# A change to a kernel

A Trainium2 kernel in raw Bass. Each change is traced through the code before it is run; then its result is given, and at the end why.

## The inputs

From the reference program:

~~~python
kernel_name = 'mk_xattn_seq_d4_seqx_r8_168a00'
~~~

The reference program's inputs, by name, type and shape:

~~~text
x: float32 [4, 256, 128]
ctx_1024: float32 [4, 256, 128]
pos_BxS2: int32 [4, 256]
L0_xattn_Wq: float32 [128, 128]
L0_xattn_bq: float32 [128]
L0_xattn_Wk: float32 [128, 128]
L0_xattn_Wv: float32 [128, 128]
L0_xattn_bv: float32 [128]
L0_xattn_Wo: float32 [128, 128]
L0_xattn_bo: float32 [128]
L1_xattn_attn_qkv_w: float32 [128, 384]
L1_xattn_attn_qkv_b: float32 [384]
L1_xattn_attn_proj_w: float32 [128, 128]
L1_xattn_attn_proj_b: float32 [128]
L1_xattn_crs_qkv_w: float32 [128, 384]
L1_xattn_crs_qkv_b: float32 [384]
L1_xattn_crs_proj_w: float32 [128, 128]
L1_xattn_crs_proj_b: float32 [128]
L1_xattn_mlp_fc1_w: float32 [128, 512]
L1_xattn_mlp_fc1_b: float32 [512]
L1_xattn_mlp_fc2_w: float32 [512, 128]
L1_xattn_mlp_fc2_b: float32 [128]
L1_xattn_ada_w: float32 [128, 1152]
L1_xattn_ada_b: float32 [1152]
L2_xattn_W_qkv: float32 [384, 128]
L2_xattn_b_qkv: float32 [384]
L2_xattn_W_o: float32 [128, 128]
L2_xattn_b_o: float32 [128]
L2_xattn_ln_gamma: float32 [128]
L2_xattn_ln_beta: float32 [128]
L3_xattn_Wq: float32 [128, 128]
L3_xattn_bq: float32 [128]
L3_xattn_Wk: float32 [128, 128]
L3_xattn_bk: float32 [128]
L3_xattn_Wv: float32 [128, 128]
L3_xattn_bv: float32 [128]
L3_xattn_Wo: float32 [128, 128]
L3_xattn_bo: float32 [128]
L3_xattn_ln_gamma: float32 [128]
L3_xattn_ln_beta: float32 [128]
~~~

## The kernel

This version passes the check below. Parts that the changes do not touch are left out, as marked.

~~~python
from contextlib import ExitStack
import numpy as np
import concourse.bass as bass
import concourse.mybir as mybir
F32 = mybir.dt.float32
BF16 = mybir.dt.bfloat16
I32 = mybir.dt.int32
ALU = mybir.AluOpType
ACT = mybir.ActivationFunctionType
AX = mybir.AxisListType
B, T, D = 4, 256, 128
H, DH = 16, 8
P = 128
NT = T // P
PAIRS = H // 2
SCALE = float(DH) ** -0.5
PHASES = 5
UNITS = PHASES * B
MAX_POS = 512
POS_CHUNKS = MAX_POS // P
PARTS = 3
SLOTS = ((0, 2), (1, 1), (2, 0), (0, 1), (1, 0), (0, 0))
SLOT_ROWS = 2 * DH
MAX_ROW = SLOT_ROWS * len(SLOTS)
MAX_ROWS = 4
SCORE_ROWS = MAX_ROW + MAX_ROWS
STACK_BUFS = 3
BANK = 512
CHUNK = BANK
SMALL_BUFS, MAX_BUFS, SCORE_BUFS = 2, 2, 3
PROB_BUFS = 8
SPLIT_ON_DVE = (("k", 1), ("k", 2))
W_NAMES = ["q0", "q0r", "k0", "k0r", "v0", "o0",
# ... lines 34 to 37 left out
W_AT = {n: i for i, n in enumerate(W_NAMES)}
W_GROUPS = (("q0", "o0"), ("q1", "fc2d"), ("ada0", "ada8"), ("q3", "o4"))
V_NAMES = (["bq0", "bq0r", "bv0", "bq1", "bk1", "bv1", "bq2", "bk2", "bv2", "bq3", "bk3", "bv3",
            "bq4", "bk4", "bv4", "g4", "b4"] + [f"fc1_{i}" for i in range(4)] + [f"ada_{i}" for i in range(9)])
V_AT = {n: i for i, n in enumerate(V_NAMES)}
R_NAMES = ["bo0", "bo1", "bo2", "bfc2", "bo3", "g3", "b3", "bo4", "gate1", "gate2", "gate3"]
R_AT = {n: i for i, n in enumerate(R_NAMES)}
C_IDENT, C_IOTA = 0, P
C_COLS = P + POS_CHUNKS
ROPE_ROWS = PARTS * DH
ROPE_COLS = POS_CHUNKS * ROPE_ROWS + 2 * D
def halves(phase):
    return phase in (1, 2)
def n_banks(u):
    return PAIRS if halves(u // B) else 2 * PAIRS
def n_chunks(u):
    return PAIRS if halves(u // B) else H
def group_of_chunk(n):
    u = 0
    while n >= n_chunks(u):
        n -= n_chunks(u)
        u += 1
    return u, n * 4 // n_chunks(u)
def splitter(kind, u):
    return "dve" if (kind, u // B) in SPLIT_ON_DVE or u < 1 else "pool"
OFF_PE = {"rstd": None, "norm": None, "stack_max": None, "split_q": "pool", "split_k": "pool", "gate_bias": "pool",
          "stack_q": "dma", "stack_k": "dma"}
class Plan:
    def __init__(self):
        self.steps, self.done, self.count = [], {}, {"small": 0, "max": 0, "score": 0}
        self.free = dict(pe=0, act=0, dve=0, pool=0, dma=0)
        self.warm_at = 0
    def run(self, engine, after, cost):
        self.free[engine] = max(self.free[engine], after) + cost
        return self.free[engine]
    def waits(self, st):
        kind, u = (st[1], st[2]) if st[0] == "small" else st[:2]
        phase = u // B
        need = []
        if kind in ("split_q", "split_k"):
            return [("part", kind[-1], u)]
        if kind == "gate_bias":
            return [("gate", u)]
        if kind == "stack_max":
            return [("max_t", u)]
        if kind in ("stack_q", "stack_k"):
            return [("split" + kind[5:], u, kind == "stack_k")]
        if st[0] == "small" and self.count["small"] >= SMALL_BUFS:
            need.append(("bank", "small", self.count["small"] - SMALL_BUFS))
        if kind == "max":
# ... lines 88 to 115 left out
        elif kind in ("q", "k", "v"):
# ... lines 117 to 129 left out
            need.append(("onehot", u))
        elif kind == "rope":
            need.append(("pick", u // 2))
        elif kind == "gamma":
            need.append(("quant_abs",))
        elif kind in ("mod", "gate"):
            need.append(("silu",))
        elif kind == "unstack":
            need += [("raw", u)] + [("heads_t", u - 1)] * (u > 0)
        elif kind == "heads_t":
            need += [("unstack", u)] + [("out_proj", u - 1)] * (u > 0)
        elif kind == "out_proj":
            need.append(("heads_t", u))
# ... lines 143 to 158 left out
        elif kind in ("fc1_lo", "fc1_hi"):
            need.append(("norm_t", u))
        elif kind == "fc2":
            need.append(("fc1_hi", u))
        elif kind == "x_t":
            need.append(("mlp_added", u))
        return need
    def start(self, st):
        engine = OFF_PE.get(st[0], "pe")
        if engine == "pool" and st[0] != "gate_bias" and splitter(st[0][-1], st[1]) == "dve":
            engine = None
        t = self.free.get(engine, 0)
        for name in self.waits(st):
            if name not in self.done:
                return None
            t = max(t, self.done[name])
        return t
    def append(self, st, t):
        kind, u = (st[1], st[2]) if st[0] == "small" else st[:2]
        phase = u // B
        done, run = self.done, self.run
# ... lines 180 to 192 left out
        if kind in ("split_q", "split_k"):
            on = splitter(kind[-1], u)
            done[kind, u, st[2]] = run(on, t, 2200 if on == "pool" else 1100)
            return
        if kind == "gate_bias":
            done[kind, u] = run("pool", t, 1050)
            return
        if kind == "stack_max":
            done["placed", "max", u] = run("dma", t, 650) + 2000
            return
        if kind in ("stack_q", "stack_k"):
            done["placed", kind[-1], u] = run("dma", t, 6 * 650) + 2000
            return
# ... lines 206 to 213 left out
        if st[0] in self.count:
# ... lines 215 to 228 left out
            if st[2] == 3:
                done["raw", u] = run("act", t, 480) + 180
        elif kind in ("q", "k"):
            if phase == 0:
                t = run("dve", t, 720)
                full = run("dve", t, 400)
                part = run("act", full, 650)
            else:
                t = part = run("act", t, 720 if kind == "q" else 1080)
            done["part", kind, u] = part
            done[kind, u] = t
        elif kind == "v":
            done["v", u] = t = run("act", t, 350) + 100
# ... lines 242 to 253 left out
        elif kind == "fc2":
            t = run("dve", t, 350)
            done["mlp_added", u] = run("dve", t, 350) + 150
        elif kind in ("gate", "mod", "gamma"):
            t = run("dve", t, 400)
            done[kind, u] = t
            if kind == "gamma":
                done["quant",] = run("dve", t, 5000)
        else:
            cost = {"heads_t": 370, "norm_t": 450, "x_t": 300, "fc1_lo": 1400, "fc1_hi": 1400, "rope": 480, "pick": 480}[kind]
            done[kind, u] = t = run("act", t, cost) + 150
        if st[0] in self.count:
            done["bank", st[0], n] = t
def make_schedule():
    units = range(UNITS)
    streams = [
# ... lines 270 to 277 left out
        [("small", k, u) for u in units for k in ("k", "q", "v")],
        [("max", u, i) for u in units for i in range(n_banks(u))],
        [("value", u, k) for u in units for k in range(4)],
        [("score", u, c) for u in units for c in range(n_chunks(u))],
        [("small", *s) for i in range(B // 2) for s in (("pick", i), ("rope", 2 * i), ("rope", 2 * i + 1))],
        [("small", "mod", 0)] + [("small", "gate", i) for i in range(2 * B)] + [("small", "gamma", 0)],
        [("gate_bias", i, 0) for i in range(2 * B)],
    ]
    plan = Plan()
    plan.done.update({("onehot", 0): 7000, ("onehot", 1): 10000, ("silu",): 12000, ("loads",): 20000, ("quant_abs",): 30000,
                      ("loads0",): 9500})
    at = [0] * len(streams)
    while True:
        ready = []
        for rank, (stream, i) in enumerate(zip(streams, at)):
            if i < len(stream):
                t = plan.start(stream[i])
# ... lines 295 to 304 left out
def build(nc, a):
# ... lines 306 to 308 left out
    for st in steps:
        assert st not in order, st
        order[st] = seen.get(st[0], 0)
        seen[st[0]] = order[st] + 1
    def no(*step):
        return order[step]
    with ExitStack() as ctx:
        def sb(name, shape, dt=F32):
            return ctx.enter_context(nc.sbuf_tensor(name, shape, dt))
        def sem(name):
            return ctx.enter_context(nc.semaphore(name))
        w = sb("w", [P, len(W_NAMES), D])
        vec = sb("vec", [P, len(V_NAMES)])
# ... lines 322 to 326 left out
        pos_i = sb("pos_i", [P, B * T], I32)
        pos_f = sb("pos_f", [P, B * T])
        pos_neg = sb("pos_neg", [P, B * T])
        onehot = sb("onehot", [P, POS_CHUNKS, B * T], BF16)
        rope_table = sb("rope_table", [P, ROPE_COLS], BF16)
# ... lines 332 to 334 left out
        src_t = sb("src_t", [P, B, T])
        ctx_t = sb("ctx_t", [P, B, T])
        silu = sb("silu", [P, 4, 2 * B])
        silu_rep = sb("silu_rep", [P, 2 * B, P])
        mods = sb("mods", [P, 6, 2 * B])
        gates = sb("gates", [P, 2 * B, 3, D])
        gate_bias = sb("gate_bias", [P, 2 * B, 3, D])
        quant = sb("quant", [P, 4, D])
        quant2 = sb("quant2", [P, 4, D])
        quant_s = sb("quant_s", [P, 3, 4])
        q_f = sb("q_f", [P, 2, 2, T])
        rope_a = sb("rope_a", [P, T])
        rope_b = sb("rope_b", [P, T])
        split_r = sb("split_r", [P, 2, 2, T])
        q_parts = sb("q_parts", [P, 2, PARTS, T], BF16)
# ... lines 350 to 372 left out
        ps_max = [ctx.enter_context(nc.psum_tensor(f"ps_max{i}", [P, BANK], F32)) for i in range(MAX_BUFS)]
        ps_score = [ctx.enter_context(nc.psum_tensor(f"ps_score{i}", [P, BANK], F32)) for i in range(SCORE_BUFS)]
        ps_heads = ctx.enter_context(nc.psum_tensor("ps_heads", [P, BANK], F32))
        ps_smalls = [ctx.enter_context(nc.psum_tensor(f"ps_small{i}", [P, BANK], F32)) for i in range(SMALL_BUFS)]
        const_loaded = sem("const_loaded")
        w_loaded = [sem(f"w_loaded{i}") for i in range(len(W_GROUPS))]
        ctx_loaded = sem("ctx_loaded")
        src_loaded = sem("src_loaded")
        x_loaded = sem("x_loaded")
        vec_loaded = sem("vec_loaded")
        rows_loaded = sem("rows_loaded")
        pos_loaded = sem("pos_loaded")
        q_placed = [sem(f"q_placed{i}") for i in range(STACK_BUFS)]
        k_placed = [sem(f"k_placed{i}") for i in range(STACK_BUFS)]
        max_placed = [sem(f"max_placed{i}") for i in range(STACK_BUFS)]
        out_stored = sem("out_stored")
        k_cleared = sem("k_cleared")
        v_cleared = sem("v_cleared")
        ones_set = sem("ones_set")
        dve_const = sem("dve_const")
        rope_loaded = sem("rope_loaded")
        onehot_ready = sem("onehot_ready")
        silu_exp = sem("silu_exp")
        silu_ready = sem("silu_ready")
        quant_abs = sem("quant_abs")
        quant_ready = sem("quant_ready")
        gate_bias_ready = sem("gate_bias_ready")
        small_ready = sem("small_ready")
        small_used = [sem(f"small_used{i}") for i in range(SMALL_BUFS)]
        max_scored = sem("max_scored")
        max_taken = sem("max_taken")
        max_split = sem("max_split")
# ... lines 405 to 422 left out
        def W(name, n=1):
            return w[:, W_AT[name]:W_AT[name] + n, :].rearrange("p a b -> p (a b)")
        def V(name):
            return vec[:, V_AT[name]:V_AT[name] + 1]
        def row2(name):
            return rows[:, R_AT[name]:R_AT[name] + 1, :].broadcast_to([P, NT, D])
        def chunks_until(u):
            return sum(n_chunks(v) for v in range(u + 1))
        def banks_until(u):
            return no("max", u, n_banks(u) - 1) + 1
        def used(n):
            return small_used[n % SMALL_BUFS], n // SMALL_BUFS + 1
        def operands(kind, u):
            if kind in ("q", "k", "v") and u >= B and (kind == "q" or halves(u // B)):
                return [("x_t" if (u - B) // B == 2 else "norm_t", u - B)]
            return {"rope": [("pick", u // 2)], "heads_t": [("unstack", u)], "out_proj": [("heads_t", u)], "fc1_lo": [("norm_t", u)],
                    "fc2": [("fc1_lo", u), ("fc1_hi", u)]}.get(kind, [])
        def until(seq, u):
            return seq[u % STACK_BUFS], u // STACK_BUFS + 1
        def kv_source(u):
            return src_t if halves(u // B) else ctx_t
        def keys_tile(phase, s):
            return s if phase == 1 else 1 - s
        def part_views(kind, u):
            if kind == "q":
                return [(slice(0, P), [q_parts[:, u % 2, j, :] for j in range(PARTS)])]
            return [(slice(64 * par, 64 * par + 64), [k_parts[64 * par:64 * par + 64, u % 2, j, par, :] for j in range(PARTS)])
                    for par in range(2)]
        def turn(kind, u):
            other = "k" if kind == "q" else "q"
            return 1 if no("small", kind, u) < no("small", other, u) else 2
        def split_done(kind, u):
            return (q_split[u % 2], u // 2 + 1) if kind == "q" else (k_split[u % 2], 2 * (u // 2 + 1))
        def split(engine, ops, link, kind, u, half):
            which = 0 if kind == "q" else 1
            if half == 0:
                if u // B:
                    engine.wait_ge(*used(no("small", kind, u)))
                else:
                    engine.wait_ge(first_part, 2 * u + turn(kind, u))
                if u >= 2:
                    s_, n_ = until(q_placed if kind == "q" else k_placed, u - 2)
                    engine.wait_ge(s_, 16 * len(SLOTS) * n_)
            lines, part = part_views(kind, u)[half]
            full, rest = q_f[lines, u % 2, which, :], split_r[lines, u % 2, which, :]
            link(ops.tensor_tensor(rest, full, part[0], ALU.subtract))
            link(ops.tensor_tensor(part[1], full, part[0], ALU.subtract))
            done = split_done(kind, u)
            ops.tensor_tensor(part[2], rest, part[1], ALU.subtract).then_inc(done[0], 1)
            engine.wait_ge(done[0], done[1] - (kind == "k" and half == 0))
        def new_x(u):
            if u // B in (0, 4):
                return used(no("small", "out_proj", u))
            return x_updated, u - B + 1
        @block.sync
        def _(sp):
            def load_w(g):
                lo, hi = W_AT[W_GROUPS[g][0]], W_AT[W_GROUPS[g][1]] + 1
                sp.dma_start(w[:, lo:hi, :], a["w"][:, lo * D:hi * D].rearrange("p (a b) -> p a b", b=D)
                             ).then_inc(w_loaded[g], 16)
            sp.dma_start(const[:, :], a["const"]).then_inc(const_loaded, 16)
            load_w(0)
            sp.dma_start(src_t[:, :, :], a["x_t"].rearrange("b c t -> c b t")).then_inc(src_loaded, 16)
            sp.dma_start(x[:, :, :, :].rearrange("p b n c -> p (b n) c"),
                         a["x"].rearrange("b (n p) c -> p (b n) c", p=P)).then_inc(x_loaded, 16)
            load_w(2)
            load_w(1)
            load_w(3)
            for st in steps:
                if st[0] in ("stack_q", "stack_k"):
                    kind, u = st[0][-1], st[1]
                    buf = u % STACK_BUFS
                    if u >= STACK_BUFS:
                        sp.wait_ge(scored, chunks_until(u - STACK_BUFS))
                    sp.wait_ge(*split_done(kind, u))
                    for slot, (q_part, k_part) in enumerate(SLOTS):
                        r = SLOT_ROWS * slot
                        if kind == "q":
                            sp.dma_start(q_stack[r:r + SLOT_ROWS, buf, :, :], q_parts[:, u % 2, q_part, :]
                                         ).then_inc(q_placed[buf], 16)
                        else:
                            sp.dma_start(k_stack[r:r + SLOT_ROWS, buf, :, :].rearrange("p h t -> p (h t)"),
                                         k_parts[:, u % 2, k_part, :, :].rearrange("p a t -> p (a t)")
                                         ).then_inc(k_placed[buf], 16)
                if st[0] == "stack_max":
                    u = st[1]
                    sp.wait_ge(*used(no("small", "max_t", u)))
                    sp.dma_start(q_stack[MAX_ROW:MAX_ROW + MAX_ROWS, u % STACK_BUFS, :, :], max_rows[:, u % 2, :]
                                 ).then_inc(max_placed[u % STACK_BUFS], 16)
                if st[0] == "small" and st[1] == "out_proj" and st[2] // B == PHASES - 1:
                    b = st[2] % B
                    sp.wait_ge(*used(no(*st)))
                    sp.dma_start(a["out"][b].rearrange("(n p) c -> p n c", p=P), x[:, b, :, :]
                                 ).then_inc(out_stored, 16)
            sp.wait_ge(out_stored, 16 * B)
        @block.gpsimd
        def _(pool):
            chain = [0]
            def link(ins):
                chain[0] += 1
                ins.then_inc(pool_chain, 1)
                pool.wait_ge(pool_chain, chain[0])
            link(nc.gpsimd.memset(minus_half[:, :], -0.5))
            for par in range(2):
                rows_ = slice(64 * (1 - par), 64 * (1 - par) + 64)
                link(nc.gpsimd.memset(k_parts[rows_, :, :, par, :].rearrange("p b j t -> p (b j) t"), 0.0))
            nc.gpsimd.memset(minus_half[:, :], -0.5).then_inc(k_cleared, 1)
            pool.wait_ge(k_cleared, 1)
            two_ones = float(np.array([0x3F803F80], np.uint32).view(np.float32)[0])
            r = slice(MAX_ROW, MAX_ROW + MAX_ROWS)
            r_even = slice(MAX_ROW, MAX_ROW + MAX_ROWS // 2)
            for buf in range(STACK_BUFS):
                link(nc.gpsimd.memset(k_stack[r, buf, 1::2, :].bitcast(F32), two_ones))
                link(nc.gpsimd.memset(k_stack[r_even, buf, 1::2, :].bitcast(F32), 0.0))
                link(nc.gpsimd.memset(k_stack[r, buf, 0::2, :].bitcast(F32), 0.0))
                nc.gpsimd.memset(k_stack[r_even, buf, 0::2, :].bitcast(F32), two_ones).then_inc(ones_set, 1)
                pool.wait_ge(ones_set, buf + 1)
            for st in steps:
                if st[0] in ("split_q", "split_k") and splitter(st[0][-1], st[1]) == "pool":
                    split(pool, nc.gpsimd, link, st[0][-1], st[1], st[2])
                if st[0] == "gate_bias":
                    i = st[1]
                    pool.wait_ge(*used(no("small", "gate", i)))
                    if i == 0:
                        pool.wait_ge(rows_loaded, 16)
                    nc.gpsimd.tensor_tensor(gate_bias[:, i, :, :], gates[:, i, :, :],
                                            rows[:, R_AT["bo1"]:R_AT["bfc2"] + 1, :], ALU.mult).then_inc(gate_bias_ready, 1)
                    pool.wait_ge(gate_bias_ready, i + 1)
                if st[0] == "score" and st[2] == 0:
                    u = st[1]
                    phase, b = divmod(u, B)
                    if phase == 0 and b == 0:
                        pool.wait_ge(x_loaded, 16)
                        pool.wait_ge(rows_loaded, 16)
                    if phase:
                        pool.wait_ge(*new_x(u - B))
                    if phase == 3:
                        pool.wait_ge(mlp_added, b + 1)
                    if u >= 2:
                        pool.wait_ge(*new_x(u - 2))
                    if phase in (1, 2):
                        if u == B:
                            pool.wait_ge(gate_bias_ready, 2 * B)
                        add = gate_bias[:, 2 * b:2 * b + 2, phase - 1, :]
                    else:
                        add = row2({0: "bo0", 3: "bo3", 4: "bo4"}[phase])
                    nc.gpsimd.tensor_tensor(base[:, u % 2, :, :], x[:, b, :, :], add, ALU.add).then_inc(base_ready, 1)
                    pool.wait_ge(base_ready, u + 1)
                if st[0] == "rstd":
                    pool.wait_ge(var_ready, no(*st) + 1)
# ... lines 573 to 584 left out
        def _(pe):
            def mm(out, lhs_t, rhs, start=True, stop=True, **k):
                return nc.tensor.matmul(out, lhs_t, rhs, start=start, stop=stop, **k)
            pe.wait_ge(const_loaded, 16)
            for st in steps:
# ... lines 590 to 671 left out
                elif st[0] == "small":
# ... lines 673 to 680 left out
                    if kind == "pick":
                        pe.wait_ge(rope_loaded, 16)
                        pe.wait_ge(onehot_ready, u + 1)
                        for c in range(POS_CHUNKS):
# ... lines 685 to 691 left out
                    elif kind == "mod":
                        pe.wait_ge(w_loaded[2], 16)
                        pe.wait_ge(silu_ready, 2)
                        for i, k in enumerate((0, 1, 3, 4, 6, 7)):
                            last = mm(out[:, 2 * B * i:2 * B * (i + 1)], W(f"ada{k}"), silu[:, 3, :])
                    elif kind == "gate":
                        last = mm(out[:, 0:3 * D].rearrange("p (a b) -> p a b", a=3), silu_rep[:, u, :],
                                  w[:, W_AT["ada2"]:W_AT["ada8"] + 1:3, :])
                    elif kind == "gamma":
                        pe.wait_ge(quant_abs, 1)
                        pe.wait_ge(dve_const, 2)
                        last = mm(out[:, 0:4], mean_mat[:, :], quant_s[:, 0, :])
                    elif kind in ("q", "k"):
                        if u == 0:
                            pe.wait_ge(w_loaded[0], 16)
                            pe.wait_ge(src_loaded if kind == "q" else ctx_loaded, 16)
                        if u == B and kind == "q":
                            pe.wait_ge(w_loaded[1], 16)
                        if u == 3 * B and kind == "q":
                            pe.wait_ge(w_loaded[3], 16)
                        if u == 4 * B and kind == "q":
                            pe.wait_ge(quant_ready, 1)
                        src = (src_t if kind == "q" else kv_source(u))[:, b, :]
                        last = mm(out[:, 0:T], W(f"{kind}{phase}"), src)
                        if phase == 0:
                            last = mm(out[:, T:2 * T], W(f"{kind}0r"), src)
                    elif kind == "v":
                        for kt in range(NT):
# ... lines 720 to 753 left out
                        pe.wait_ge(mlp_added, b + 1)
                        for qt in range(NT):
                            last = nc.tensor.transpose(out[:, qt * P:(qt + 1) * P], x[:, b, qt, :], ident)
                    last.then_inc(small_ready, 1)
        @block.scalar
        def _(act):
            act.dma_start(pos_i[:, :], a["pos"].rearrange("b t -> (b t)").partition_broadcast(P)).then_inc(pos_loaded, 16)
            act.dma_start(rope_table[:, :], a["rope"].bitcast(BF16)).then_inc(rope_loaded, 16)
            act.dma_start(vec[:, :], a["vec"]).then_inc(vec_loaded, 16)
            act.dma_start(ctx_t[:, :, :], a["ctx_t"].rearrange("b c t -> c b t")).then_inc(ctx_loaded, 16)
            act.dma_start(rows[:, :, :].rearrange("p r c -> p (r c)"), a["rows"].partition_broadcast(P)
                          ).then_inc(rows_loaded, 16)
            act.wait_ge(ctx_loaded, 16)
            nc.scalar.activation(silu[:, 0, :].rearrange("p (b s) -> p b s", b=B), ctx_t[:, :, 0:2], ACT.Exp,
                                 scale=-1.0).then_inc(silu_exp, 1)
            act.wait_ge(vec_loaded, 16)
            for st in steps:
                if st[0] == "score":
                    _, u, c = st
# ... lines 773 to 784 left out
                elif st[0] == "small":
# ... lines 786 to 832 left out
                    elif kind == "norm_t":
# ... lines 834 to 836 left out
                        if phase == 3:
                            nc.scalar.activation(src_t[:, b, :], ps_small[:, 0:T], ACT.Identity, bias=V("b4"),
                                                 scale=V("g4")).then_inc(small_used[n % SMALL_BUFS], 1)
                        else:
                            for s in range(NT):
# ... lines 842 to 853 left out
                    elif kind == "x_t":
                        act.wait_ge(small_ready, n + 1)
                        nc.scalar.activation(src_t[:, b, :], ps_small[:, 0:T], ACT.Copy).then_inc(small_used[n % SMALL_BUFS], 1)
        @block.vector
        def _(dve):
            chain = [0]
            def link(ins):
                chain[0] += 1
                ins.then_inc(dve_chain, 1)
                dve.wait_ge(dve_chain, chain[0])
            def place_onehot(i):
                cols = slice(2 * i * T, 2 * (i + 1) * T)
                link(nc.vector.tensor_copy(pos_f[:, cols], pos_i[:, cols]))
                link(nc.vector.tensor_scalar(pos_neg[:, cols], pos_f[:, cols], 0.0, float(MAX_POS), ALU.is_lt, ALU.mult))
                link(nc.vector.tensor_tensor(pos_f[:, cols], pos_f[:, cols], pos_neg[:, cols], ALU.add))
                link(nc.vector.tensor_scalar(pos_f[:, cols], pos_f[:, cols], 0.0, float(MAX_POS - 1), ALU.max, ALU.min))
                for c in range(POS_CHUNKS):
                    last = nc.vector.tensor_scalar(onehot[:, c, cols], pos_f[:, cols], const[:, C_IOTA + c:C_IOTA + c + 1],
                                                   None, ALU.is_equal)
                last.then_inc(onehot_ready, 1)
            def norm_stats(src, eps):
                for qt in range(NT):
                    last = nc.vector.bn_stats(stats[:, qt, :], src[:, qt, :])
                link(last)
                for qt in range(NT):
                    last = nc.vector.bn_aggr(mean_var[:, qt, :], stats[:, qt, :])
                link(last)
                nc.vector.tensor_scalar(var_eps[:, :], mean_var[:, :, 1], eps, None, ALU.add).then_inc(var_ready, 1)
            def norm_apply(src):
                for qt in range(NT):
                    last = nc.vector.tensor_scalar(normed[:, qt, :], src[:, qt, :], mean_var[:, qt, 0:1],
                                                   rstd[:, qt:qt + 1], ALU.subtract, ALU.mult)
                return last
            def clear_v(buf):
                link(nc.vector.memset(v_cols[:, buf, :, :, :].rearrange("p n h c -> p (n h c)"), 0.0))
                for i in range(2):
                    v = v_cols[:, buf, :, :, :].rearrange("p n (g r) c -> p (n g) r c", g=2)[:, :, 4 * i:4 * i + 4, 16 * i + 8:16 * i + 16]
                    last = nc.vector.memset(v, 1.0)
                last.then_inc(v_cleared, 1)
            clear_v(0)
            dve.wait_ge(const_loaded, 16)
            dve.wait_ge(pos_loaded, 16)
            place_onehot(0)
            clear_v(1)
            clear_v(2)
            nc.vector.tensor_copy(ident16[:, :], ident).then_inc(dve_const, 1)
            nc.vector.memset(mean_mat[:, :], 1.0 / (D * D)).then_inc(dve_const, 1)
            place_onehot(1)
            dve.wait_ge(silu_exp, 1)
            link(nc.vector.tensor_scalar(silu[:, 1, :], silu[:, 0, :], 1.0, None, ALU.add))
            link(nc.vector.reciprocal(silu[:, 2, :], silu[:, 1, :]))
            link(nc.vector.tensor_tensor(silu[:, 3, :].rearrange("p (b s) -> p b s", b=B), ctx_t[:, :, 0:2],
                                         silu[:, 2, :].rearrange("p (b s) -> p b s", b=B), ALU.mult))
            nc.vector.tensor_copy(silu_rep[:, :, :], silu[:, 3, :].unsqueeze(2).broadcast_to([P, 2 * B, P])
                                  ).then_inc(silu_ready, 2)
            def quantise():
                wt = w[:, W_AT["q4"]:W_AT["o4"] + 1, :]
                link(nc.vector.tensor_scalar(quant_s[:, 2, :], quant_s[:, 1, :], 1e-5, None, ALU.add))
                link(nc.vector.reciprocal(quant_s[:, 0, :], quant_s[:, 2, :]))
                link(nc.vector.tensor_tensor(quant[:, :, :], wt, quant_s[:, 0, :].unsqueeze(2).broadcast_to([P, 4, D]),
                                             ALU.mult))
                link(nc.vector.tensor_scalar(quant2[:, :, :], quant[:, :, :], -0.5, None, ALU.is_lt))
                link(nc.vector.scalar_tensor_tensor(quant[:, :, :], quant[:, :, :], 0.5, quant2[:, :, :],
                                                    ALU.is_gt, ALU.subtract))
                link(nc.vector.tensor_tensor(quant2[:, :, :], quant[:, :, :],
                                             quant_s[:, 1, :].unsqueeze(2).broadcast_to([P, 4, D]), ALU.mult))
                link(nc.vector.tensor_tensor(quant[:, :, :], quant2[:, :, :], wt, ALU.subtract))
                nc.vector.tensor_tensor(wt, wt, quant[:, :, :], ALU.add).then_inc(quant_ready, 1)
            for st in steps:
                if st[0] == "max":
                    _, u, i = st
                    n = no(*st)
                    if i == 0 and u >= 2:
                        dve.wait_ge(max_split, u - 1)
# ... lines 928 to 931 left out
                    else:
                        pair, qt = divmod(i, NT)
                        src = ps_max[n % 2][:, :].rearrange("p (a k) -> p a k", a=2)
                        dst = neg_max[:, u % 2, qt, :, pair]
                    nc.vector.tensor_reduce(dst, src, AX.X, ALU.max, negate=True).then_inc(max_taken, 1)
                    if i == n_banks(u) - 1:
                        dve.wait_ge(max_taken, n + 1)
# ... lines 939 to 942 left out
                        link(nc.vector.tensor_copy(mp[:, :, 0, :], m))
                        nc.vector.tensor_tensor(mp[:, :, 1, :], m, mp[:, :, 0, :], ALU.subtract).then_inc(max_split, 1)
                elif st[0] in ("split_q", "split_k"):
                    if splitter(st[0][-1], st[1]) == "dve":
# ... lines 947 to 961 left out
                elif st[0] == "small":
# ... lines 963 to 966 left out
                    if kind in ("q", "k") and phase == 0:
                        dve.wait_ge(small_ready, n + 1)
                        dve.wait_ge(*used(no("small", "rope", u)))
                        if u >= 2:
                            dve.wait_ge(*split_done(kind, u - 2))
# ... lines 972 to 974 left out
                        if kind == "q":
                            if u == 0:
                                dve.wait_ge(vec_loaded, 16)
                            nc.vector.scalar_tensor_tensor(rope_a[:, :], ps_small[:, 0:T], V("bq0"), cos, ALU.add, ALU.mult)
                            last = nc.vector.scalar_tensor_tensor(rope_b[:, :], ps_small[:, T:2 * T], V("bq0r"), sin,
                                                                  ALU.add, ALU.mult)
                        else:
                            nc.vector.tensor_tensor(rope_a[:, :], ps_small[:, 0:T], cos, ALU.mult)
                            last = nc.vector.tensor_tensor(rope_b[:, :], ps_small[:, T:2 * T], sin, ALU.mult)
                        last.then_inc(small_used[n % SMALL_BUFS], 1)
                        dve.wait_ge(*used(n))
                        nc.vector.tensor_tensor(q_f[:, u % 2, 0 if kind == "q" else 1, :], rope_a[:, :], rope_b[:, :],
                                                ALU.add).then_inc(roped, 1)
                    elif kind == "mod":
                        dve.wait_ge(small_ready, n + 1)
                        for k in range(6):
                            last = nc.vector.tensor_scalar(mods[:, k, :], ps_small[:, 2 * B * k:2 * B * (k + 1)],
                                                           V(f"ada_{(0, 1, 3, 4, 6, 7)[k]}"), float(k % 2), ALU.add, ALU.add)
                        last.then_inc(small_used[n % SMALL_BUFS], 1)
                    elif kind == "gate":
# ... lines 995 to 1000 left out
                        if u == 2 * B - 1:
                            dve.wait_ge(w_loaded[3], 16)
                            nc.vector.tensor_reduce(quant_s[:, 0, :], w[:, W_AT["q4"]:W_AT["o4"] + 1, :], AX.X, ALU.add,
                                                    apply_absolute_value=True).then_inc(quant_abs, 1)
                    elif kind == "gamma":
                        dve.wait_ge(small_ready, n + 1)
                        nc.vector.tensor_copy(quant_s[:, 1, :], ps_small[:, 0:4]).then_inc(small_used[n % SMALL_BUFS], 1)
                        dve.wait_ge(*used(n))
                        quantise()
                    elif kind == "max_t":
                        dve.wait_ge(small_ready, n + 1)
                        if u >= 2:
                            s_, n_ = until(max_placed, u - 2)
                            dve.wait_ge(s_, 16 * n_)
                        nc.vector.tensor_copy(max_rows[:, u % 2, :], ps_small[:, :].bitcast(BF16)[0:32, 0:T]).then_inc(small_used[n % SMALL_BUFS], 1)
# ... lines 1016 to 1022 left out
                    elif kind == "out_proj":
# ... lines 1024 to 1030 left out
                        if phase in (1, 2):
# ... lines 1032 to 1034 left out
                            to = gated[:, :, :] if phase == 1 else xb
                            nc.vector.tensor_tensor(to, gated[:, :, :], bs, ALU.add).then_inc(x_updated, 1)
                            dve.wait_ge(*new_x(u))
                            norm_stats(to, 1e-6)
# ... lines 1039 to 1064 left out
    def col(wt, k):
        return wt[:, k * D:(k + 1) * D]
# ... lines 1067 to 1097 left out
def constants():
# ... lines 1099 to 1108 left out
    d = np.tile(np.repeat(np.arange(DH), PAIRS), 2)
# ... lines 1110 to 1117 left out
def kernel(**inputs):
# ... lines 1119 to 1124 left out
    for name, v in {**host_layout(inputs), **constants()}.items():
        v = _np.ascontiguousarray(v)
        arrays[f"in_{name}"] = v
        aps[name] = nc.dram_tensor(f"in_{name}", v.shape, _mybir.dt.from_np(v.dtype), kind="ExternalInput").ap()
    aps["out"] = nc.dram_tensor("out_0", (B, T, D), F32, kind="ExternalOutput").ap()
# ... lines 1130 to 1133 left out
~~~

## The check

Each version is built for the chip and then run in the instruction-level simulator with its race detector on. The run must end, and the outputs must be finite and agree with the reference within bounds. A version can fail by a data race, a semaphore race, a deadlock, NaN or inf, wrong values, a read of memory that it has not written, or a refusal by the build. The simulator fills memory that was never written with NaN and refuses most reads of bytes that still belong to an earlier tile.

## Change 1, to the kernel above

~~~diff
--- before.py
+++ after.py
@@ -61,6 +61,7 @@
 def splitter(kind, u):
     return "dve" if (kind, u // B) in SPLIT_ON_DVE or u < 1 else "pool"
 OFF_PE = {"rstd": None, "norm": None, "stack_max": None, "split_q": "pool", "split_k": "pool", "gate_bias": "pool",
+          "quantise": "pool",
           "stack_q": "dma", "stack_k": "dma"}
 class Plan:
     def __init__(self):
@@ -78,6 +79,8 @@
             return [("part", kind[-1], u)]
         if kind == "gate_bias":
             return [("gate", u)]
+        if kind == "quantise":
+            return [("gamma", 0)]
         if kind == "stack_max":
             return [("max_t", u)]
         if kind in ("stack_q", "stack_k"):
@@ -133,7 +136,7 @@
         elif kind == "gamma":
             need.append(("quant_abs",))
         elif kind in ("mod", "gate"):
-            need.append(("silu",))
+            need.append(("silu",) if kind == "mod" else ("score", 0, 0))
         elif kind == "unstack":
             need += [("raw", u)] + [("heads_t", u - 1)] * (u > 0)
         elif kind == "heads_t":
@@ -165,7 +168,7 @@
         return need
     def start(self, st):
         engine = OFF_PE.get(st[0], "pe")
-        if engine == "pool" and st[0] != "gate_bias" and splitter(st[0][-1], st[1]) == "dve":
+        if st[0] in ("split_q", "split_k") and splitter(st[0][-1], st[1]) == "dve":
             engine = None
         t = self.free.get(engine, 0)
         for name in self.waits(st):
@@ -196,6 +199,9 @@
             return
         if kind == "gate_bias":
             done[kind, u] = run("pool", t, 1050)
+            return
+        if kind == "quantise":
+            done[("quant",) if u == 3 else (kind, u)] = run("pool", t, 4000)
             return
         if kind == "stack_max":
             done["placed", "max", u] = run("dma", t, 650) + 2000
@@ -232,6 +238,12 @@
             if phase == 0:
                 t = run("dve", t, 720)
                 full = run("dve", t, 400)
+                if (kind, u) == ("q", 0):
+                    done["onehot", 1] = run("dve", 0, 3000)
+                    run("dve", 0, 1100)
+                if (kind, u) == ("q", 1):
+                    done["silu",] = run("dve", 0, 1500)
+                    run("dve", 0, 1100)
                 part = run("act", full, 650)
             else:
                 t = part = run("act", t, 720 if kind == "q" else 1080)
@@ -257,8 +269,6 @@
         elif kind in ("gate", "mod", "gamma"):
             t = run("dve", t, 400)
             done[kind, u] = t
-            if kind == "gamma":
-                done["quant",] = run("dve", t, 5000)
         else:
             cost = {"heads_t": 370, "norm_t": 450, "x_t": 300, "fc1_lo": 1400, "fc1_hi": 1400, "rope": 480, "pick": 480}[kind]
             done[kind, u] = t = run("act", t, cost) + 150
@@ -281,11 +291,11 @@
         [("score", u, c) for u in units for c in range(n_chunks(u))],
         [("small", *s) for i in range(B // 2) for s in (("pick", i), ("rope", 2 * i), ("rope", 2 * i + 1))],
         [("small", "mod", 0)] + [("small", "gate", i) for i in range(2 * B)] + [("small", "gamma", 0)],
-        [("gate_bias", i, 0) for i in range(2 * B)],
+        [("gate_bias", i, 0) for i in range(2 * B)] + [("quantise", i, 0) for i in range(4)],
     ]
     plan = Plan()
-    plan.done.update({("onehot", 0): 7000, ("onehot", 1): 10000, ("silu",): 12000, ("loads",): 20000, ("quant_abs",): 30000,
-                      ("loads0",): 9500})
+    plan.done.update({("onehot", 0): 6500, ("loads0",): 6500, ("loads",): 20000, ("quant_abs",): 30000})
+    plan.free.update(dve=7000, pool=14500)
     at = [0] * len(streams)
     while True:
         ready = []
@@ -339,8 +349,7 @@
         mods = sb("mods", [P, 6, 2 * B])
         gates = sb("gates", [P, 2 * B, 3, D])
         gate_bias = sb("gate_bias", [P, 2 * B, 3, D])
-        quant = sb("quant", [P, 4, D])
-        quant2 = sb("quant2", [P, 4, D])
+        quant = sb("quant", [P, 2, D])
         quant_s = sb("quant_s", [P, 3, 4])
         q_f = sb("q_f", [P, 2, 2, T])
         rope_a = sb("rope_a", [P, T])
@@ -376,12 +385,12 @@
         ps_smalls = [ctx.enter_context(nc.psum_tensor(f"ps_small{i}", [P, BANK], F32)) for i in range(SMALL_BUFS)]
         const_loaded = sem("const_loaded")
         w_loaded = [sem(f"w_loaded{i}") for i in range(len(W_GROUPS))]
-        ctx_loaded = sem("ctx_loaded")
-        src_loaded = sem("src_loaded")
+        ctx_loaded = [sem(f"ctx_loaded{i}") for i in range(2)]
+        src_loaded = [sem(f"src_loaded{i}") for i in range(2)]
         x_loaded = sem("x_loaded")
         vec_loaded = sem("vec_loaded")
         rows_loaded = sem("rows_loaded")
-        pos_loaded = sem("pos_loaded")
+        pos_loaded = [sem(f"pos_loaded{i}") for i in range(2)]
         q_placed = [sem(f"q_placed{i}") for i in range(STACK_BUFS)]
         k_placed = [sem(f"k_placed{i}") for i in range(STACK_BUFS)]
         max_placed = [sem(f"max_placed{i}") for i in range(STACK_BUFS)]
@@ -395,6 +404,7 @@
         silu_exp = sem("silu_exp")
         silu_ready = sem("silu_ready")
         quant_abs = sem("quant_abs")
+        gamma_ready = sem("gamma_ready")
         quant_ready = sem("quant_ready")
         gate_bias_ready = sem("gate_bias_ready")
         small_ready = sem("small_ready")
@@ -480,9 +490,15 @@
                 lo, hi = W_AT[W_GROUPS[g][0]], W_AT[W_GROUPS[g][1]] + 1
                 sp.dma_start(w[:, lo:hi, :], a["w"][:, lo * D:hi * D].rearrange("p (a b) -> p a b", b=D)
                              ).then_inc(w_loaded[g], 16)
+            def load_batches(dst, src, i):
+                sp.dma_start(dst[:, 2 * i:2 * i + 2, :], a[src][2 * i:2 * i + 2].rearrange("b c t -> c b t")
+                             ).then_inc((src_loaded if src == "x_t" else ctx_loaded)[i], 16)
             sp.dma_start(const[:, :], a["const"]).then_inc(const_loaded, 16)
             load_w(0)
-            sp.dma_start(src_t[:, :, :], a["x_t"].rearrange("b c t -> c b t")).then_inc(src_loaded, 16)
+            load_batches(ctx_t, "ctx_t", 0)
+            load_batches(src_t, "x_t", 0)
+            load_batches(ctx_t, "ctx_t", 1)
+            load_batches(src_t, "x_t", 1)
             sp.dma_start(x[:, :, :, :].rearrange("p b n c -> p (b n) c"),
                          a["x"].rearrange("b (n p) c -> p (b n) c", p=P)).then_inc(x_loaded, 16)
             load_w(2)
@@ -537,9 +553,24 @@
                 link(nc.gpsimd.memset(k_stack[r, buf, 0::2, :].bitcast(F32), 0.0))
                 nc.gpsimd.memset(k_stack[r_even, buf, 0::2, :].bitcast(F32), two_ones).then_inc(ones_set, 1)
                 pool.wait_ge(ones_set, buf + 1)
+            def quantise(i):
+                at = W_AT["q4"] + i
+                wt, ratio, low = w[:, at, :], quant[:, 0, :], quant[:, 1, :]
+                gamma, scale = quant_s[:, 1, i:i + 1], quant_s[:, 2, i:i + 1]
+                link(nc.gpsimd.tensor_scalar(ratio, wt, scale, None, ALU.mult))
+                link(nc.gpsimd.tensor_scalar(low, ratio, -0.5, None, ALU.is_lt))
+                link(nc.gpsimd.tensor_scalar(ratio, ratio, 0.5, None, ALU.is_gt))
+                link(nc.gpsimd.tensor_tensor(ratio, ratio, low, ALU.subtract))
+                link(nc.gpsimd.tensor_scalar(low, ratio, gamma, None, ALU.mult))
+                link(nc.gpsimd.tensor_tensor(ratio, low, wt, ALU.subtract))
+                nc.gpsimd.tensor_tensor(wt, wt, ratio, ALU.add).then_inc(quant_ready, 1)
+                pool.wait_ge(quant_ready, i + 1)
             for st in steps:
                 if st[0] in ("split_q", "split_k") and splitter(st[0][-1], st[1]) == "pool":
                     split(pool, nc.gpsimd, link, st[0][-1], st[1], st[2])
+                if st[0] == "quantise":
+                    pool.wait_ge(gamma_ready, 1)
+                    quantise(st[1])
                 if st[0] == "gate_bias":
                     i = st[1]
                     pool.wait_ge(*used(no("small", "gate", i)))
@@ -702,15 +733,16 @@
                         pe.wait_ge(dve_const, 2)
                         last = mm(out[:, 0:4], mean_mat[:, :], quant_s[:, 0, :])
                     elif kind in ("q", "k"):
-                        if u == 0:
-                            pe.wait_ge(w_loaded[0], 16)
-                            pe.wait_ge(src_loaded if kind == "q" else ctx_loaded, 16)
-                        if u == B and kind == "q":
+                        if phase == 0:
+                            if u == 0:
+                                pe.wait_ge(w_loaded[0], 16)
+                            pe.wait_ge((src_loaded if kind == "q" else ctx_loaded)[b // 2], 16)
+                        if u == B:
                             pe.wait_ge(w_loaded[1], 16)
-                        if u == 3 * B and kind == "q":
+                        if u == 3 * B:
                             pe.wait_ge(w_loaded[3], 16)
-                        if u == 4 * B and kind == "q":
-                            pe.wait_ge(quant_ready, 1)
+                        if u == 4 * B:
+                            pe.wait_ge(quant_ready, 4)
                         src = (src_t if kind == "q" else kv_source(u))[:, b, :]
                         last = mm(out[:, 0:T], W(f"{kind}{phase}"), src)
                         if phase == 0:
@@ -757,13 +789,17 @@
                     last.then_inc(small_ready, 1)
         @block.scalar
         def _(act):
-            act.dma_start(pos_i[:, :], a["pos"].rearrange("b t -> (b t)").partition_broadcast(P)).then_inc(pos_loaded, 16)
-            act.dma_start(rope_table[:, :], a["rope"].bitcast(BF16)).then_inc(rope_loaded, 16)
-            act.dma_start(vec[:, :], a["vec"]).then_inc(vec_loaded, 16)
-            act.dma_start(ctx_t[:, :, :], a["ctx_t"].rearrange("b c t -> c b t")).then_inc(ctx_loaded, 16)
+            for i in range(2):
+                cols = slice(2 * i * T, 2 * (i + 1) * T)
+                act.dma_start(pos_i[:, cols], a["pos"].rearrange("b t -> (b t)")[cols].partition_broadcast(P)
+                              ).then_inc(pos_loaded[i], 16)
+                if i == 0:
+                    act.dma_start(rope_table[:, :], a["rope"].bitcast(BF16)).then_inc(rope_loaded, 16)
+                    act.dma_start(vec[:, :], a["vec"]).then_inc(vec_loaded, 16)
             act.dma_start(rows[:, :, :].rearrange("p r c -> p (r c)"), a["rows"].partition_broadcast(P)
                           ).then_inc(rows_loaded, 16)
-            act.wait_ge(ctx_loaded, 16)
+            for i in range(2):
+                act.wait_ge(ctx_loaded[i], 16)
             nc.scalar.activation(silu[:, 0, :].rearrange("p (b s) -> p b s", b=B), ctx_t[:, :, 0:2], ACT.Exp,
                                  scale=-1.0).then_inc(silu_exp, 1)
             act.wait_ge(vec_loaded, 16)
@@ -863,6 +899,7 @@
                 dve.wait_ge(dve_chain, chain[0])
             def place_onehot(i):
                 cols = slice(2 * i * T, 2 * (i + 1) * T)
+                dve.wait_ge(pos_loaded[i], 16)
                 link(nc.vector.tensor_copy(pos_f[:, cols], pos_i[:, cols]))
                 link(nc.vector.tensor_scalar(pos_neg[:, cols], pos_f[:, cols], 0.0, float(MAX_POS), ALU.is_lt, ALU.mult))
                 link(nc.vector.tensor_tensor(pos_f[:, cols], pos_f[:, cols], pos_neg[:, cols], ALU.add))
@@ -892,33 +929,17 @@
                 last.then_inc(v_cleared, 1)
             clear_v(0)
             dve.wait_ge(const_loaded, 16)
-            dve.wait_ge(pos_loaded, 16)
             place_onehot(0)
-            clear_v(1)
-            clear_v(2)
             nc.vector.tensor_copy(ident16[:, :], ident).then_inc(dve_const, 1)
             nc.vector.memset(mean_mat[:, :], 1.0 / (D * D)).then_inc(dve_const, 1)
-            place_onehot(1)
-            dve.wait_ge(silu_exp, 1)
-            link(nc.vector.tensor_scalar(silu[:, 1, :], silu[:, 0, :], 1.0, None, ALU.add))
-            link(nc.vector.reciprocal(silu[:, 2, :], silu[:, 1, :]))
-            link(nc.vector.tensor_tensor(silu[:, 3, :].rearrange("p (b s) -> p b s", b=B), ctx_t[:, :, 0:2],
-                                         silu[:, 2, :].rearrange("p (b s) -> p b s", b=B), ALU.mult))
-            nc.vector.tensor_copy(silu_rep[:, :, :], silu[:, 3, :].unsqueeze(2).broadcast_to([P, 2 * B, P])
-                                  ).then_inc(silu_ready, 2)
-            def quantise():
-                wt = w[:, W_AT["q4"]:W_AT["o4"] + 1, :]
-                link(nc.vector.tensor_scalar(quant_s[:, 2, :], quant_s[:, 1, :], 1e-5, None, ALU.add))
-                link(nc.vector.reciprocal(quant_s[:, 0, :], quant_s[:, 2, :]))
-                link(nc.vector.tensor_tensor(quant[:, :, :], wt, quant_s[:, 0, :].unsqueeze(2).broadcast_to([P, 4, D]),
-                                             ALU.mult))
-                link(nc.vector.tensor_scalar(quant2[:, :, :], quant[:, :, :], -0.5, None, ALU.is_lt))
-                link(nc.vector.scalar_tensor_tensor(quant[:, :, :], quant[:, :, :], 0.5, quant2[:, :, :],
-                                                    ALU.is_gt, ALU.subtract))
-                link(nc.vector.tensor_tensor(quant2[:, :, :], quant[:, :, :],
-                                             quant_s[:, 1, :].unsqueeze(2).broadcast_to([P, 4, D]), ALU.mult))
-                link(nc.vector.tensor_tensor(quant[:, :, :], quant2[:, :, :], wt, ALU.subtract))
-                nc.vector.tensor_tensor(wt, wt, quant[:, :, :], ALU.add).then_inc(quant_ready, 1)
+            def modulation_input():
+                dve.wait_ge(silu_exp, 1)
+                link(nc.vector.tensor_scalar(silu[:, 1, :], silu[:, 0, :], 1.0, None, ALU.add))
+                link(nc.vector.reciprocal(silu[:, 2, :], silu[:, 1, :]))
+                link(nc.vector.tensor_tensor(silu[:, 3, :].rearrange("p (b s) -> p b s", b=B), ctx_t[:, :, 0:2],
+                                             silu[:, 2, :].rearrange("p (b s) -> p b s", b=B), ALU.mult))
+                nc.vector.tensor_copy(silu_rep[:, :, :], silu[:, 3, :].unsqueeze(2).broadcast_to([P, 2 * B, P])
+                                      ).then_inc(silu_ready, 2)
             for st in steps:
                 if st[0] == "max":
                     _, u, i = st
@@ -985,6 +1006,12 @@
                         dve.wait_ge(*used(n))
                         nc.vector.tensor_tensor(q_f[:, u % 2, 0 if kind == "q" else 1, :], rope_a[:, :], rope_b[:, :],
                                                 ALU.add).then_inc(roped, 1)
+                        if (kind, u) == ("q", 0):
+                            place_onehot(1)
+                            clear_v(1)
+                        if (kind, u) == ("q", 1):
+                            modulation_input()
+                            clear_v(2)
                     elif kind == "mod":
                         dve.wait_ge(small_ready, n + 1)
                         for k in range(6):
@@ -1006,7 +1033,8 @@
                         dve.wait_ge(small_ready, n + 1)
                         nc.vector.tensor_copy(quant_s[:, 1, :], ps_small[:, 0:4]).then_inc(small_used[n % SMALL_BUFS], 1)
                         dve.wait_ge(*used(n))
-                        quantise()
+                        link(nc.vector.tensor_scalar(quant_s[:, 0, :], quant_s[:, 1, :], 1e-5, None, ALU.add))
+                        nc.vector.reciprocal(quant_s[:, 2, :], quant_s[:, 0, :]).then_inc(gamma_ready, 1)
                     elif kind == "max_t":
                         dve.wait_ge(small_ready, n + 1)
                         if u >= 2:
~~~

### Trace

1. Hunks in order.
- Planner: `OFF_PE` gains "quantise"; `waits` ties it to `("gamma", 0)`; gates now need `("score", 0, 0)`; `start` restricts the splitter test to split steps; `append` costs quantise and sets `("quant",)` at u 3. `("onehot", 1)` appears at q 0 and `("silu",)` at q 1; the stream gains four quantise steps; initial times change.
- Buffers: `quant` becomes [P,2,D]; `quant2` goes.
- Semaphores: `ctx_loaded`, `src_loaded`, `pos_loaded` become pairs; `gamma_ready` is new.
- SP: `load_batches` loads ctx_t and src_t in halves.
- Pool: `quantise(i)` on w[q4+i].
- PE: per-half load waits; weight waits for k as well as q; `quant_ready` 4.
- ACT: pos in halves, ctx load moved away, both ctx waits before Exp.
- DVE: pos wait inside `place_onehot`; `place_onehot(1)`, `clear_v(1)` after q 0; `modulation_input()`, `clear_v(2)` after q 1; gamma ends with the reciprocal.

2. Planner names. A quantise step is `("quantise", i, 0)`, so `st[:2]` gives kind "quantise", u = i. Its wait `("gamma", 0)` is set by `done[kind, u] = t` for `("small","gamma",0)`. Trips 0, 1, 2 set `("quantise", i)`, trip 3 sets `("quant",)`. In `start`, the old test would call `splitter(st[0][-1], ...)` with "e"; the new test skips it, and engine stays "pool". The setter of `("score", 0, 0)` is in left-out append lines, so its existence is not decided here.

3. Does any PE pick or mod come before its DVE producer in the step list? Pick 1 needs `("onehot", 1)`, created only when q 0 is appended, so DVE reaches `place_onehot(1)` at q 0 without depending on pick 1: q 0 needs rope 0, which needs pick 0 and onehot_ready 1. That first increment comes before the loop. Similarly mod needs `("silu",)`, made at q 1, whose rope 1 uses pick 0. No cycle in these.

4. Gates lost the silu name. Is `silu_rep` ready when PE reads it? The stream holds mod first, then gates 0..7, and PE mod executes `pe.wait_ge(silu_ready, 2)`. Every gate follows on PE, so the removed planner name is covered. `silu_ready` gets its 2 from the last copy, after the linked write of silu[:,3].

5. Can gates arrive too late for Pool? At score(4, 0) Pool waits `gate_bias_ready >= 8`, incremented by Pool itself. All eight gate_bias steps must precede that step in `steps`. Gates become eligible after score(0,0), while units 0 to 3 hold 64 score chunks; eight gates and eight 1050 ns bias steps have ample span in the greedy model. The selection code and most small-bank rules are left out, so the ordering is plausible rather than proved.

6. The source loads. DMA i writes batches 2i and 2i+1 of ctx_t or src_t, sized [P,2,T] on both sides, +16 on that half's own semaphore. PE k 0, k 1 wait `ctx_loaded[0]`; k 2, k 3 wait `ctx_loaded[1]`; q likewise on src. v b reads ctx_t in phase 0 and comes after k b in `("k","q","v")`. Later phases follow phase 0 on PE. ACT waits both ctx halves before Exp over all batches; DVE reads ctx_t after `silu_exp`, inheriting both. Two DMAs never share a semaphore, which matters because the Trainium skill (DMA: Bandwidth & Descriptors) warns that intermediate counts say nothing of landed data. All readers printed are ordered.

7. pos halves: cols 0..511 with `pos_loaded[0]`, 512..1023 with `pos_loaded[1]`. `place_onehot(i)` reads exactly those columns after its wait. The old whole-load wait has a counterpart in each call. `const_loaded` is still waited before the first call.

8. Removed DVE order: clear_v. v_cleared reaches 1 before the loop, 2 after q 0, 3 after q 1. Does ACT's v 0 wait for more than 1? If it waited 3, v 0 would block bank reuse by q 1 two smalls later and hang. That wait is in left-out ACT lines. The counter increments once per buffer, as `ones_set` does, which fits a wait of u+1: v 1 needs 2, available after q 0; v 2 needs 3, available after q 1. Nothing printed contradicts this.

9. DVE neighbours. After the q 0 `q_f` add, `place_onehot(1)` writes pos_f, pos_neg and onehot columns 512+, with PE reading only columns under 512 before onehot_ready 2. `clear_v(1)` touches buffer 1, and `modulation_input` touches silu[:,1:4] and silu_rep, unread before silu_ready. DVE's wait on `silu_exp` depends on ACT code before its step loop, which depends only on loads. ACT therefore does not need DVE there.

10. Gamma arithmetic. The reduce writes quant_s[:,0]; PE reads it; DVE copies gamma into [:,1] after small_ready and waits `used(n)`. The linked add rewrites [:,0], after PE has finished reading. The reciprocal writes [:,2] and increments gamma_ready. Pool reads [:,1] as gamma and [:,2] as scale: the swapped rows match the new names, so no stale eps value is used.

11. Pool quantise, i = 0: ratio = w*scale; low = (ratio < -0.5); ratio = (ratio > 0.5); ratio -= low, giving -1, 0 or 1; low = ratio*gamma; ratio = low - w; w += ratio. The low comparison precedes overwriting ratio, and every op is linked. This is the old formula. Trip 3 leaves quant_ready at 4. Each trip waits i+1 before reusing ratio. All operands are SBUF fp32 with full partitions and [P,1] scalars; the Trainium skill's GPSIMD page forbids PSUM operands, and none are here. It does not list the comparisons allowed there.

12. Who else touches w[q4..o4]? `load_w(3)` is waited by DVE before the abs reduce, itself before quant_abs, gamma and gamma_ready. PE reads them only in phase 4, with k 16 or q 16, whichever is first, waiting `quant_ready >= 4`; v and out_proj follow. The added k-side waits at 4, 12 and 16 only tighten. Pool's own path to quantise needs gamma, which needs gates and DVE, not phase 4.

13. Weighing. No printed fault stands. The riskiest new access is Pool rewriting phase-4 weights, closed by `gamma_ready` before and `pe.wait_ge(quant_ready, 4)` after. Residual doubt lies in the unseen v_cleared wait and the moved gate ordering. The forecast is a pass.

Verdict before the run: it passes the check (chance of passing: 82 in 100).

### Result

The version passed the check.

## Why change 1 passed

A near version failed with a semaphore race:

~~~text
SemaphoreRace: DVE (I-5331) waits for semaphore $110 pos_loaded >= 16, which can be met by Activation (I-4082) (incremented it to 16) and also by Activation (I-4085) (incremented it to 32): on hardware the wait may pass after either.
~~~

From that version to this one (the hunks that bear on the fault; one other is left out):

~~~diff
--- before.py
+++ after.py
@@ -386,10 +386,10 @@
         const_loaded = sem("const_loaded")
         w_loaded = [sem(f"w_loaded{i}") for i in range(len(W_GROUPS))]
-        ctx_loaded = sem("ctx_loaded")
-        src_loaded = sem("src_loaded")
+        ctx_loaded = [sem(f"ctx_loaded{i}") for i in range(2)]
+        src_loaded = [sem(f"src_loaded{i}") for i in range(2)]
         x_loaded = sem("x_loaded")
         vec_loaded = sem("vec_loaded")
         rows_loaded = sem("rows_loaded")
-        pos_loaded = sem("pos_loaded")
+        pos_loaded = [sem(f"pos_loaded{i}") for i in range(2)]
         q_placed = [sem(f"q_placed{i}") for i in range(STACK_BUFS)]
         k_placed = [sem(f"k_placed{i}") for i in range(STACK_BUFS)]
@@ -493,5 +493,5 @@
             def load_batches(dst, src, i):
                 sp.dma_start(dst[:, 2 * i:2 * i + 2, :], a[src][2 * i:2 * i + 2].rearrange("b c t -> c b t")
-                             ).then_inc(src_loaded if src == "x_t" else ctx_loaded, 16)
+                             ).then_inc((src_loaded if src == "x_t" else ctx_loaded)[i], 16)
             sp.dma_start(const[:, :], a["const"]).then_inc(const_loaded, 16)
             load_w(0)
@@ -737,5 +737,5 @@
                             if u == 0:
                                 pe.wait_ge(w_loaded[0], 16)
-                            pe.wait_ge(src_loaded if kind == "q" else ctx_loaded, 16 if b < 2 else 32)
+                            pe.wait_ge((src_loaded if kind == "q" else ctx_loaded)[b // 2], 16)
                         if u == B:
                             pe.wait_ge(w_loaded[1], 16)
@@ -793,5 +793,5 @@
                 cols = slice(2 * i * T, 2 * (i + 1) * T)
                 act.dma_start(pos_i[:, cols], a["pos"].rearrange("b t -> (b t)")[cols].partition_broadcast(P)
-                              ).then_inc(pos_loaded, 16)
+                              ).then_inc(pos_loaded[i], 16)
                 if i == 0:
                     act.dma_start(rope_table[:, :], a["rope"].bitcast(BF16)).then_inc(rope_loaded, 16)
@@ -799,5 +799,6 @@
             act.dma_start(rows[:, :, :].rearrange("p r c -> p (r c)"), a["rows"].partition_broadcast(P)
                           ).then_inc(rows_loaded, 16)
-            act.wait_ge(ctx_loaded, 32)
+            for i in range(2):
+                act.wait_ge(ctx_loaded[i], 16)
             nc.scalar.activation(silu[:, 0, :].rearrange("p (b s) -> p b s", b=B), ctx_t[:, :, 0:2], ACT.Exp,
                                  scale=-1.0).then_inc(silu_exp, 1)
@@ -899,5 +900,5 @@
             def place_onehot(i):
                 cols = slice(2 * i * T, 2 * (i + 1) * T)
-                dve.wait_ge(pos_loaded, 16 * (i + 1))
+                dve.wait_ge(pos_loaded[i], 16)
                 link(nc.vector.tensor_copy(pos_f[:, cols], pos_i[:, cols]))
                 link(nc.vector.tensor_scalar(pos_neg[:, cols], pos_f[:, cols], 0.0, float(MAX_POS), ALU.is_lt, ALU.mult))
~~~

The easiest place to break is the split of one load into two halves in flight together. Here `pos_loaded[i]`, `src_loaded[i]` and `ctx_loaded[i]` each count one DMA to 16. `place_onehot(i)` waits `pos_loaded[i]`, PE waits index `b // 2`, and ACT waits both context halves.

The near version issued both pos halves from ACT onto one `pos_loaded`, with nothing waiting between them. DVE (I-5331) waited for 16. The message says Activation I-4082 or I-4085 could meet that wait. Its text names no data race.

The deciding rule is in the message and in the Trainium skill's page "DMA: Bandwidth & Descriptors", which agree: two DMAs in flight on one semaphore post engine completions that mix, so 16 need not mean that the first half has landed. `place_onehot(0)` could then read unlanded bytes of `pos_i`.

The near version's shared `src_loaded` and `ctx_loaded`, with `16 if b < 2 else 32`, had the same form at 16. The message does not reach them, so whether they would be reported is not run. Waits for the total of 32, such as ACT's, were sound as totals.

The Pool rewrite of the weights is bracketed by `gamma_ready` and `pe.wait_ge(quant_ready, 4)`. The simulator pass does not settle chip behaviour.

The trace in hindsight. The forecast was right. Step 6 decided it, citing the shared-semaphore rule for the source halves; step 7 paired each pos half with its own semaphore and columns.

Step 11 is false in "every op is linked": `quantise` has seven instructions, six go through `link`, and the last increments `quant_ready` and is followed by `pool.wait_ge(quant_ready, i + 1)`. Step 6's "Two DMAs never share a semaphore" holds for the input loads only: the six stack copies of a unit share `q_placed[buf]` or `k_placed[buf]`, and the printed wait in `split` is for their total, `16 * len(SLOTS) * n_`.

Steps 2, 5 and 8 leaned on left-out lines: the setter of `("score", 0, 0)`, the place of the gates in the schedule, and the wait on `v_cleared`. The pass settles all three for this build: the schedule completed and the run ended. It also shows that the build took the Pool comparisons left open in step 11.

To carry over. When one DMA load is split into pieces in flight together, check that each piece whose arrival is waited for separately has its own semaphore; on a shared one only the total is a safe wait.
